# A change to a kernel

A Trainium2 kernel in raw Bass. Each change is traced through the code before it is run; then its result is given, and at the end why.

## The inputs

The reference program's inputs, by name, type and shape:

~~~text
x: float32 [16, 256, 256]
ctx_1024: float32 [16, 120, 256]
mask_BxSxS2_ik1: int32 [16, 256, 120]
L0_xattn_Wq: float32 [256, 256]
L0_xattn_Wkv: float32 [256, 512]
L0_ffn_W1: float32 [8, 256, 1024]
L0_ffn_b1: float32 [8, 1024]
L0_ffn_W2: float32 [8, 1024, 256]
L0_ffn_b2: float32 [8, 256]
L0_ffn_gate_W: float32 [256, 8]
L0_ffn_shared_W: float32 [256, 256]
L0_ffn_shared_b: float32 [256]
L0_ffn_gamma: float32 [256]
L0_ffn_beta: float32 [256]
L1_xattn_Wq: float32 [256, 256]
L1_xattn_Wk: float32 [256, 256]
L1_xattn_Wv: float32 [256, 256]
L1_ffn_weight: float32 [256, 256]
L1_ffn_bias: float32 [256]
~~~

## The kernel

This version passes the check below. Parts that the changes do not touch are left out, as marked.

~~~python
from contextlib import ExitStack
import numpy as np
import concourse.bass as bass
from concourse import mybir
from concourse.bass import IndirectOffsetOnAxis
F32 = mybir.dt.float32
BF16 = mybir.dt.bfloat16
I32 = mybir.dt.int32
U32 = mybir.dt.uint32
ALU = mybir.AluOpType
ACT = mybir.ActivationFunctionType
AX = mybir.AxisListType
P = 128
B, S, D = 16, 256, 256
TOK = B * S
TILES = TOK // P
KC = D // P
CTX = 120
# ... lines 19 to 21 left out
E, HID = 8, 1024
# ... lines 23 to 37 left out
def ge(eng, sem, value):
    if isinstance(value, int) and value <= 0:
        return
    eng.wait_ge(sem, value)
def ge_alone(eng, sem, value, met):
    if isinstance(value, int):
        ge(eng, sem, value)
        return
    eng.lower_val(value)
    eng.wait_ge(*met)
    eng.wait_ge(sem, value)
# ... lines 49 to 51 left out
        if debug is not None and name in debug:
# ... lines 53 to 60 left out
        def sb(name, shape, dt=F32, stack=outer):
            return stack.enter_context(nc.sbuf_tensor(name, shape, dt))
        def sem(name):
            return outer.enter_context(nc.semaphore(name))
# ... lines 65 to 89 left out
def attention_phase(nc, sem, ident, eps_c, shared, logits, w1_sb, s_w1, x, ctx, wq0, wkv0,
                    w1, gate_w, shared_w, shared_b, x2_d, xn2_d):
    st = ExitStack()
    with st:
        def sb(name, shape, dt=F32):
            return st.enter_context(nc.sbuf_tensor(name, shape, dt))
        def ps(name, shape, dt=F32):
            return st.enter_context(nc.psum_tensor(name, shape, dt))
# ... lines 98 to 106 left out
        xnT = sb("a_xnT", [P, KC, S])
# ... lines 108 to 115 left out
        pT = [sb(f"a_probsT{h}", [P, 4, P]) for h in range(2)]
# ... lines 117 to 135 left out
        v_ps = S_ps[0][0:CTX, 0, 0:D]
        k_ps = S_ps[0][:, 0, 0:KC * CTX].rearrange("p (k n) -> p k n", k=KC)
        ctxT_ps = S_ps[0][:, 1, 0:KC * CTX].rearrange("p (k n) -> p k n", k=KC)
# ... lines 139 to 161 left out
        s_v = sem("a_v_ready")
# ... lines 163 to 195 left out
        def exists(n, limit=TILES):
            return not isinstance(n, int) or 0 <= n < limit
        with nc.Block() as block:
            @block.sync
            def _(sp):
# ... lines 201 to 247 left out
                for u in range(2):
                    sp.wait_ge(s_x2st[u], 16 * B)
                    sp.wait_ge(s_xn2st[u], 16 * B)
            @block.gpsimd
            def _(pool):
# ... lines 253 to 273 left out
                def ln1(b):
# ... lines 275 to 283 left out
                    pool.tensor_scalar(a, a, 1.5, None, ALU.add).then_inc(s_nt1, 1)
                    pool.wait_ge(s_nt1, 4 * b + 3)
                    pool.tensor_tensor(a, a, y1[:], ALU.mult).then_inc(s_nt1, 1)
                def ln2(t):
# ... lines 288 to 296 left out
                    pool.tensor_scalar(a, a, 1.5, None, ALU.add).then_inc(s_nt2, 1)
# ... lines 298 to 309 left out
                def body(b):
                    if exists(b + 1, B):
                        ln1(b + 1)
                    if exists(2 * b - 1):
                        ln2(2 * b - 1)
                    if exists(b + 1, B):
                        key_blocks(b + 1)
                    ln2(2 * b)
# ... lines 318 to 320 left out
            def _(pe):
# ... lines 322 to 356 left out
                def scores(u, h):
                    for r in range(2):
                        rows = slice(64 * r, 64 * r + 64)
                        i = pe.matmul(S_ps[h][:, r, 0:4 * CTX], qT[rows, h, u * P:(u + 1) * P],
                                      kbd[rows, h].rearrange("p j c -> p (j c)"),
                                      start=True, stop=True)
                    i.then_inc(s_S, 1)
# ... lines 364 to 370 left out
                def weigh(t, q):
                    pe.wait_ge(s_T, 4 * t + q + 1)
                    for j in range(4):
                        i = pe.matmul(O_ps[VB * j:VB * (j + 1), q * P:(q + 1) * P],
                                      vaug[0:CTX, 4 * q + j, :], pT[q % 2][0:CTX, j, :],
                                      start=True, stop=True, skip_group_check=True)
                    i.then_inc(s_pv, 1)
# ... lines 378 to 402 left out
                def body(b):
                    for u in range(2):
# ... lines 405 to 408 left out
                        else:
                            pe.wait_ge(s_v, b + 1)
# ... lines 411 to 427 left out
                        if u == 0:
                            pe.wait_ge(s_v, b + 1)
# ... lines 430 to 450 left out
            def _(dve):
# ... lines 452 to 473 left out
                def less_max(t, h):
# ... lines 475 to 481 left out
                    dve.tensor_tensor(
                        pr[h][:].rearrange("p (r j) c -> p r j c", r=2), sc,
                        mx[h][:].rearrange("p (r j) -> p r j", r=2).unsqueeze(3)
                        .broadcast_to([P, 2, 4, CTX]), ALU.subtract).then_inc(s_sub, 1)
                def combine(t, u):
# ... lines 487 to 497 left out
                    dve.tensor_tensor(x2[u][:], x2[u][:], xres[u][:], ALU.add).then_inc(s_x2, 1)
                    dve.wait_ge(s_x2, t + 1)
                    dve.bn_stats(bn2[:], x2[u][:]).then_inc(s_bn2, 1)
                    ge_alone(dve, s_bn2, t + 1, (s_sbb, 16))
                    dve.bn_aggr(mv2[:], bn2[:]).then_inc(s_st2, 1)
# ... lines 503 to 534 left out
            def _(act):
# ... lines 536 to 539 left out
                def guess1(b):
                    act.wait_ge(s_st1, b + 1)
                    act.activation(y1[:], mv1[:, :, 1], ACT.Ln, bias=eps_c[:]).then_inc(s_ln1, 1)
                    act.wait_ge(s_ln1, b + 1)
                    act.activation(y1[:], y1[:], ACT.Exp, scale=-0.5).then_inc(s_y1, 1)
                def guess2(t):
                    act.wait_ge(s_st2, t + 1)
                    act.activation(y2[:], mv2[:, 1:2], ACT.Ln, bias=eps_c[:]).then_inc(s_ln2, 1)
                    act.wait_ge(s_ln2, t + 1)
                    act.activation(y2[:], y2[:], ACT.Exp, scale=-0.5).then_inc(s_y2, 1)
                def keep_inputs(b):
                    act.wait_ge(s_xnT_p, b + 1)
                    act.copy(xnT[:], xnT_ps).then_inc(s_xnT, 1)
                    act.wait_ge(s_ctxT_p, b + 1)
                    act.copy(ctxT[:], ctxT_ps).then_inc(s_ctxT, 1)
                def keep_projected(b):
                    act.wait_ge(s_k_p, b + 1)
                    ge(act, s_kbd, b)
                    act.copy(kT[:], k_ps).then_inc(s_k, 1)
                    act.wait_ge(s_q_p, b + 1)
                    act.copy(qT[:], q_ps).then_inc(s_q, 1)
                def keep_values(b):
                    act.wait_ge(s_v_p, b + 1)
                    ge(act, s_pv, 8 * b)
                    act.copy(vaug[0:CTX, :, 0:DH], v_ps.rearrange("p (h v) -> p h v", v=DH)
                             ).then_inc(s_v, 1)
                def exponents(t, h):
                    act.wait_ge(s_sub, 2 * t + h + 1)
                    act.activation(pr[h][:], pr[h][:], ACT.Exp, scale=DH ** -0.5
                                   ).then_inc(s_exp, 1)
# ... lines 570 to 574 left out
                def keep_oT(t):
                    act.wait_ge(s_pv, 4 * t + 4)
                    ge(act, s_ob, t)
                    act.copy(oT[:].rearrange("p q n -> p (q n)"), O_ps[:, :]).then_inc(s_oT, 1)
# ... lines 579 to 618 left out
def routing_phase(nc, sem, w2_sb, w2, s_w2, shared, logits, weights12, gather_idx,
                  scatter_idx, tile_expert, sh_d):
    st = ExitStack()
    with st:
        def sb(name, shape, dt=F32):
            return st.enter_context(nc.sbuf_tensor(name, shape, dt))
        def ps(name, shape, dt=F32):
            return st.enter_context(nc.psum_tensor(name, shape, dt))
# ... lines 627 to 650 left out
        nt = [sb(f"r_ntiles{i}", [P, E]) for i in range(5)]
# ... lines 652 to 669 left out
        s_g = sem("r_shared_gelu")
# ... lines 671 to 678 left out
        s_v = sem("r_onehots_used")
        s_val = sem("r_values_psum")
        with nc.Block() as block:
# ... lines 682 to 701 left out
            def _(dve):
# ... lines 703 to 739 left out
                src = 0
                n = 1
                while n < TILES:
# ... lines 743 to 745 left out
                    src = 1 - src
# ... lines 747 to 753 left out
                while n < E:
                    c = nt[k]
                    dve.tensor_copy(c[:, 0:n], src_n[:, 0:n])
                    done(dve.tensor_tensor(c[:, n:], src_n[:, n:], src_n[:, 0:E - n], ALU.add))
                    src_n, n, k = c, 2 * n, k + 1
                last_tile = src_n
                start = nt[4]
                done(dve.tensor_tensor(start[:], last_tile[:], nt[0][:], ALU.subtract))
                done(dve.tensor_scalar(start[:], start[:], float(P), None, ALU.mult))
                done(dve.tensor_tensor(pos[:], total[:], c_all, ALU.subtract))
                done(dve.tensor_tensor(pos[:], pos[:], W_ps[:].rearrange("p (t e) -> p t e", e=E),
                                       ALU.add))
                done(dve.tensor_tensor(pos[:], pos[:], start[:].unsqueeze(1)
                                       .broadcast_to([P, TILES, E]), ALU.add))
                for k in range(2):
                    done(dve.tensor_tensor(tmp[:], pos[:], oh[k][:], ALU.mult))
                    done(dve.tensor_reduce(posk[:, :, k], tmp[:], AX.X, ALU.add))
# ... lines 771 to 776 left out
                with dve.Fori(0, TILES) as t:
                    for k in range(2):
                        dve.wait_ge(s_v, 2 * t + k + 1)
# ... lines 780 to 787 left out
                done(dve.tensor_tensor(ends[:], last_tile[:].unsqueeze(1).broadcast_to([P, NS, E]),
                                       iota_f[:, 0:NS].unsqueeze(2).broadcast_to([P, NS, E]),
                                       ALU.is_le))
                done(dve.tensor_reduce(te[:], ends[:], AX.X, ALU.add))
# ... lines 792 to 794 left out
                done(dve.scalar_tensor_tensor(out=val[:], in0=V_ps[:, 1, :], scalar=float(2 * P),
                                              in1=val2[:], op0=ALU.mult, op1=ALU.add))
                done(dve.tensor_scalar(val_i[:], val[:], -1.0, 0.0, ALU.add, ALU.max))
# ... lines 798 to 800 left out
                done(dve.tensor_tensor(val2[:], val2[:], val[:], ALU.add))
                done(dve.tensor_scalar(scatter_idx[:, 0:NS], val2[:], -1.0, None, ALU.add))
            @block.scalar
            def _(act):
# ... lines 805 to 809 left out
                for n in range(2):
                    act.activation(shared[:, n * half:(n + 1) * half],
                                   shared[:, n * half:(n + 1) * half], ACT.Gelu).then_inc(s_g, 1)
            @block.tensor
            def _(pe):
# ... lines 815 to 818 left out
                pe.sem_inc(s_v, 2)
# ... lines 820 to 823 left out
                add_values(0, start=True, stop=False).then_inc(s_v, 1)
                pe.wait_ge(s_lo, 2)
                add_values(1, start=False, stop=False).then_inc(s_v, 1)
                with pe.Fori(1, TILES - 1) as t:
                    for k in range(2):
                        pe.wait_ge(s_lo, 2 * t + k + 1)
                        add_values(k, start=False, stop=False).then_inc(s_v, 1)
                pe.wait_ge(s_lo, 2 * TILES - 1)
                add_values(0, start=False, stop=False).then_inc(s_v, 1)
# ... lines 833 to 835 left out
            def _(sp):
                half = TILES // 2
                for n in range(2):
                    sp.wait_ge(s_g, n + 1)
# ... lines 840 to 844 left out
def expert_phase(nc, sem, ident, w1_sb, w2_sb, b1_bc, b2_bc, s_w1, s_w2, s_b12, b1, b2,
                 gather_idx, scatter_idx, tile_expert, xn2_d, y_d):
    st = ExitStack()
    with st:
        def sb(name, shape, dt=F32):
            return st.enter_context(nc.sbuf_tensor(name, shape, dt))
        def ps(name, shape, dt=F32):
            return st.enter_context(nc.psum_tensor(name, shape, dt))
# ... lines 853 to 861 left out
        H_ps = ps("b_H", [P, HID])
        hT_ps = ps("b_hT", [P, HID])
        x_ps = ps("b_xT", [P, D])
        y_ps = ps("b_Y", [P, D])
# ... lines 866 to 877 left out
        s_y = sem("b_y_ready")
# ... lines 879 to 887 left out
        with nc.Block() as block:
# ... lines 889 to 895 left out
            def _(pool):
                def gather(n, i):
                    ge_alone(pool, s_xT_p, n - 1, (s_b12, 32))
                    ge(pool, s_x[i], 8 * (n - i))
                    pool.tensor_copy(gi[i][:], gather_idx[:, bass.ds(n, 1)]).then_inc(s_gi, 1)
                    ge_alone(pool, s_gi, n + 1, (s_b12, 32))
                    pool.indirect_dma_start(xg[i][:], None, xn2_d, IndirectOffsetOnAxis(gi[i][:], 0)
                                            ).then_inc(s_x[i], 16)
                def scatter(n, i):
                    ge_alone(pool, s_y_st[i], 8 * (n - i), (s_b12, 32))
                    pool.tensor_copy(si[i][:], scatter_idx[:, bass.ds(n, 1)]).then_inc(s_si, 1)
                    ge_alone(pool, s_si, n + 1, (s_b12, 32))
                    ge(pool, s_y, n + 1)
# ... lines 909 to 913 left out
                def body(n, i, first, last):
                    if not (isinstance(n, int) and n >= NS - 2):
                        gather(n + 2, i)
                    if not first:
                        scatter(n - 1, 1 - i)
                    if last:
                        scatter(n, i)
# ... lines 921 to 924 left out
            def _(pe):
                def turn_rows(n, i):
                    pe.wait_ge(s_x[i], 8 * (n - i) + 16)
                    ge(pe, s_xT, n)
                    for k in range(KC):
                        j = pe.transpose(x_ps[:, k * P:(k + 1) * P], xg[i][:, k * P:(k + 1) * P],
                                         ident[:])
                    j.then_inc(s_xT_p, 1)
# ... lines 933 to 947 left out
                def second_product(n, e):
                    ge(pe, s_y, n)
# ... lines 950 to 958 left out
                turn_rows(0, 0)
# ... lines 960 to 963 left out
                turn_rows(1, 1)
                def body(n, i, first, last):
# ... lines 966 to 972 left out
                    if not last:
                        first_product(n + 1, 1, e)
                        if not (isinstance(n, int) and n == NS - 2):
                            turn_rows(n + 2, i)
# ... lines 977 to 979 left out
            def _(dve):
                def bias_hidden(n, h, e):
                    dve.wait_ge(s_h_p, 2 * n + h + 1)
                    ge(dve, s_hT_p, 2 * n - 1 + h)
                    dve.tensor_tensor(hid[:, h * HH:(h + 1) * HH], H_ps[:, h * HH:(h + 1) * HH],
                                      b1_bc[:, bass.ds(e * HID + h * HH, HH)], ALU.add
# ... lines 986 to 991 left out
                def finish(n, i, e):
                    dve.wait_ge(s_y_p, n + 1)
                    ge(dve, s_y_st[i], 8 * (n - i))
                    dve.tensor_tensor(y[i][:], y_ps[:], b2_bc[:, bass.ds(e * D, D)], ALU.add
                                      ).then_inc(s_y, 1)
# ... lines 997 to 1003 left out
                def body(n, i, first, last):
                    keep_hiddenT(n, 0)
                    keep_hiddenT(n, 1)
                    if not last:
                        e = expert_of(n + 1)
                        bias_hidden(n + 1, 0, e)
                        bias_hidden(n + 1, 1, e)
                    finish(n, i, expert_of(n))
                tiles(dve, body)
            @block.scalar
            def _(act):
# ... lines 1015 to 1018 left out
                def keep_rowsT(n):
                    act.wait_ge(s_xT_p, n + 1)
                    ge(act, s_h_p, 2 * n)
                    act.copy(xT[:], x_ps[:]).then_inc(s_xT, 1)
# ... lines 1023 to 1026 left out
                def body(n, i, first, last):
                    if not last:
                        gelu(n + 1, 0)
                        gelu(n + 1, 1)
                        if not (isinstance(n, int) and n == NS - 2):
                            keep_rowsT(n + 2)
                tiles(act, body)
def second_phase(nc, sem, ident, eps_c, weights12, x2_d, sh_d, y_d, ctx, mask, gamma, beta,
                 wq1, wk1, wv1, ffn_w, ffn_b, out):
    st = ExitStack()
    with st:
        def sb(name, shape, dt=F32):
            return st.enter_context(nc.sbuf_tensor(name, shape, dt))
        def ps(name, shape, dt=F32):
            return st.enter_context(nc.psum_tensor(name, shape, dt))
        T2 = [P, 2, D]
# ... lines 1043 to 1048 left out
        fw = sb("c_fw", T2)
        fwd = sb("c_fwd", T2)
# ... lines 1051 to 1053 left out
        fb = sb("c_fb", [P, D])
        yk = [sb(f"c_yk{i}", [P, 2, 2, D]) for i in range(2)]
        sh = [sb(f"c_sh{i}", T2) for i in range(2)]
        x2 = [sb(f"c_x2_{i}", T2) for i in range(2)]
        w12 = [sb(f"c_w12_{i}", [P, 2, 2]) for i in range(2)]
        acc = sb("c_acc", T2)
        nrm = sb("c_nrm", T2)
        x3 = [sb(f"c_x3_{i}", T2) for i in range(2)]
# ... lines 1062 to 1069 stand in the diff
        bias = sb("c_bias", [P, 2, CTX])
        z = sb("c_z", [P, 2, CTX])
        nmax = sb("c_nmax", [P, 2])
        pr = sb("c_probs", [P, 2, CTX])
        psum_ = sb("c_prob_sum", [P, 2])
        rs = sb("c_rs", [P, 2])
        pT = sb("c_probsT", [P, 2, P])
        x4 = [sb(f"c_x4_{i}", T2) for i in range(2)]
        xn4 = sb("c_xn4", T2)
# ... lines 1079 to 1081 left out
        vq = sb("c_vq", T2)
        ex = sb("c_exp", T2)
        mg = sb("c_magic", T2)
        sq = sb("c_shifted", T2)
# ... lines 1086 to 1102 stand in the diff
        ctxT_ps = kv_ps[:, 0:KC * CTX].rearrange("p (k c) -> p k c", k=KC)
        v_ps = kv_ps[0:CTX, D:2 * D]
        g_ps = ps("c_g_ps", [P, KC, CTX])
        zp_ps = ps("c_zp_ps", [P, 512])
        z_ps = zp_ps[:, 0:2 * CTX].rearrange("p (u c) -> p u c", u=2)
        pT_ps = zp_ps[0:CTX, 256:512].rearrange("p (u n) -> p u n", u=2)
        o_ps = ps("c_o_ps", T2)
        xdT_ps = ps("c_xdT_ps", [P, 2, KC, P])
        f_ps = ps("c_f_ps", T2)
        s_w = sem("c_attention_weights")
        s_fw = sem("c_ffn_weight")
        s_vec = sem("c_vectors")
# ... lines 1115 to 1128 left out
        s_ctxT_p = sem("c_ctxT_psum")
        s_ctxT = sem("c_ctxT_ready")
        s_g_p = sem("c_g_psum")
        s_g = sem("c_g_ready")
        s_v_p = sem("c_v_psum")
        s_v = sem("c_v_ready")
# ... lines 1135 to 1140 left out
        s_z_p = sem("c_z_psum")
        s_z1 = sem("c_z_kept")
        s_z2 = sem("c_z_masked")
        s_mx = sem("c_max_ready")
        s_e = sem("c_probs_ready")
        s_pT_p = sem("c_probsT_psum")
        s_pT = sem("c_probsT_ready")
# ... lines 1148 to 1153 stand in the diff
        s_vq = sem("c_vq_ready")
        s_ex = sem("c_exponents")
        s_mg = sem("c_magic_ready")
        s_sq = sem("c_shifted_ready")
# ... lines 1158 to 1161 left out
        s_f_p = sem("c_ffn_psum")
        s_x4b = sem("c_x4_bias")
        s_o = sem("c_out_ready")
# ... lines 1165 to 1176 stand in the diff
        def block_maxima(dve, src, n):
            dve.tensor_reduce(am[:], src.rearrange("p u (g c) -> p (u g) c", c=BLK), AX.X,
                              ALU.max, apply_absolute_value=True).then_inc(s_am, 1)
        def scales(dve, n):
            dve.wait_ge(s_am, n + 1)
            ge(dve, s_xd, n)
            dve.tensor_scalar(sc[:], am[:], 1.0 / QMAX, TINY, ALU.mult, ALU.max
                              ).then_inc(s_sc, 1)
        def reciprocal_scales(dve, n):
            dve.wait_ge(s_sc, n + 1)
            dve.reciprocal(rsc[:], sc[:]).then_inc(s_rsc, 1)
        def blocks(a):
            return a[:].rearrange("p u (g c) -> p (u g) c", c=BLK)
        def per_block(a):
            return a[:].unsqueeze(2).broadcast_to([P, 2 * NB, BLK])
        def to_blocks(pool, src, n):
            pool.wait_ge(s_rsc, n + 1)
            ge(pool, s_sq, n)
            pool.tensor_tensor(blocks(vq), src, per_block(rsc), ALU.mult).then_inc(s_vq, 1)
        def exponents(dve, n):
            dve.wait_ge(s_vq, n + 1)
            dve.tensor_scalar(ex[:].bitcast(U32), vq[:].bitcast(U32), 0x7F800000, None,
                              ALU.bitwise_and).then_inc(s_ex, 1)
        def magic(dve, n):
            dve.wait_ge(s_ex, n + 1)
            dve.tensor_scalar(mg[:], ex[:], 1.0, ROUND3, ALU.max, ALU.mult).then_inc(s_mg, 1)
        def shift(dve, n):
            dve.wait_ge(s_mg, n + 1)
            dve.scalar_tensor_tensor(out=sq[:], in0=vq[:], scalar=TIE, in1=mg[:], op0=ALU.add,
                                     op1=ALU.add).then_inc(s_sq, 1)
        def shift_back(dve, n):
            dve.wait_ge(s_sq, n + 1)
            dve.tensor_tensor(rq[:], sq[:], mg[:], ALU.subtract).then_inc(s_rq, 1)
        def scale_back(dve, dst, n):
# ... lines 1211 to 1234 stand in the diff
            pool.tensor_scalar(c, g["mv"][:, :, 1], EPS, -0.5, ALU.add, ALU.mult
                               ).then_inc(g["s_nt"], 1)
            pool.wait_ge(g["s_nt"], 5 * n + 1)
            pool.tensor_tensor(a, a, c, ALU.mult).then_inc(g["s_nt"], 1)
            ge_alone(pool, g["s_nt"], 5 * n + 2, (s_vec, 48))
            pool.tensor_scalar(a, a, 1.5, None, ALU.add).then_inc(g["s_nt"], 1)
            pool.wait_ge(g["s_nt"], 5 * n + 3)
# ... lines 1242 to 1253 stand in the diff
                def rows(a, b):
                    return a[bass.ds(b * S, S), :].rearrange("(u p) d -> p u d", p=P)
                def load(n, i):
# ... lines 1257 to 1261 left out
                    sp.dma_start(sh[i][:], rows(sh_d, n)).then_inc(s_sh[i], 16)
                    ge(sp, s_x3, n - 1)
                    sp.dma_start(x2[i][:], rows(x2_d, n)).then_inc(s_x2[i], 16)
                def load_attention(n, i):
                    ge(sp, s_ctxT_p, n - 1)
                    sp.dma_start(ctx_t[i][0:CTX, :], ctx[bass.ds(n, 1)]
# ... lines 1268 to 1273 left out
                for dst, src in ((gam, gamma), (bet, beta), (fb, ffn_b)):
                    sp.dma_start(dst[:], src.partition_broadcast(P)).then_inc(s_vec, 16)
                load_attention(0, 0)
                for dst, src in ((wk, wk1), (wq, wq1), (wv, wv1)):
                    sp.dma_start(dst[:], src.rearrange("(k p) n -> p k n", p=P)).then_inc(s_w, 16)
                def body(n, i):
# ... lines 1280 to 1288 stand in the diff
            def _(pool):
                def keep_weights(n, i):
                    ge(pool, s_a2, n - 1)
                    pool.tensor_copy(w12[i][:], weights12[:, bass.ds(2 * n, 2), :]
                                     ).then_inc(s_w12, 1)
                def add_beta(n, i):
                    pool.wait_ge(s_x2[i], 8 * (n - i) + 16)
                    if isinstance(n, int) and n == 0:
                        pool.wait_ge(s_vec, 48)
                    pool.tensor_tensor(x2[i][:], x2[i][:],
# ... lines 1299 to 1305 stand in the diff
                    ge_alone(pool, s_keep, n + 1, (s_vec, 48))
                    pool.tensor_scalar(bias[:], keep[:], -MASKED, MASKED, ALU.mult, ALU.add
# ... lines 1308 to 1336 stand in the diff
                def add_second(n, i):
                    dve.wait_ge(s_a1, n + 1)
                    for u in range(2):
                        a = dve.scalar_tensor_tensor(out=acc[:, u, :], in0=yk[i][:, u, 1, :],
                                                     scalar=w12[i][:, u, 1:2], in1=acc[:, u, :],
                                                     op0=ALU.mult, op1=ALU.add)
                    a.then_inc(s_a2, 1)
                def add_shared(n, i):
                    dve.wait_ge(s_a2, n + 1)
                    dve.wait_ge(s_sh[i], 8 * (n - i) + 16)
                    dve.scalar_tensor_tensor(out=acc[:], in0=sh[i][:], scalar=0.5, in1=acc[:],
                                             op0=ALU.mult, op1=ALU.add).then_inc(s_acc, 1)
# ... lines 1349 to 1355 stand in the diff
                    ge(dve, s_mb, n)
                    dve.tensor_scalar(keep[:], mk[i][:], 0.0, None, ALU.not_equal
                                      ).then_inc(s_keep, 1)
                def scaled(n):
                    dve.wait_ge(s_z_p, n + 1)
                    ge(dve, s_e, n)
                    dve.scalar_tensor_tensor(out=z[:], in0=z_ps, scalar=float(D) ** -0.5,
                                             in1=keep[:], op0=ALU.mult, op1=ALU.mult
                                             ).then_inc(s_z1, 1)
                def masked(n):
                    dve.wait_ge(s_z1, n + 1)
                    dve.wait_ge(s_mb, n + 1)
                    dve.tensor_tensor(z[:], z[:], bias[:], ALU.add).then_inc(s_z2, 1)
# ... lines 1369 to 1371 left out
                def probs_sums(n):
                    dve.wait_ge(s_e, n + 1)
                    dve.reciprocal(rs[:], psum_[:]).then_inc(s_rs, 1)
                def attended(n, i):
# ... lines 1376 to 1392 stand in the diff
                reciprocal_scales(dve, 0)
                exponents(dve, 0)
                magic(dve, 0)
                shift(dve, 0)
# ... lines 1397 to 1458 stand in the diff
                def keep_xnT(n):
                    act.wait_ge(s_xnT_p, n + 1)
                    ge(act, s_z_p, n)
                    act.copy(xnT[:], xnT_ps[:]).then_inc(s_xnT, 1)
                def keep_context(n):
# ... lines 1464 to 1476 stand in the diff
                    ge(act, s_rs, n)
                    for u in range(2):
                        a = act.activation(pr[:, u, :], z[:, u, :], ACT.Exp, bias=nmax[:, u:u + 1],
                                           accum_out=psum_[:, u:u + 1])
                    a.then_inc(s_e, 1)
                def keep_probsT(n):
                    act.wait_ge(s_pT_p, n + 1)
                    ge(act, s_o_p, n)
                    act.copy(pT[0:CTX], pT_ps).then_inc(s_pT, 1)
                def keep_xdT(n):
                    act.wait_ge(s_xdT_p, n + 2)
                    ge(act, s_f_p, n)
                    act.copy(xdT[:], xdT_ps[:]).then_inc(s_xdT, 1)
                load_exp_and_log(nc, act)
                act.wait_ge(s_wT_p, 1)
                act.copy(wkT[:], xnT_ps[:]).then_inc(s_wT, 1)
                act.wait_ge(s_wT_p, 2)
                act.copy(wqT[:], w_ps[:]).then_inc(s_wT, 1)
# ... lines 1495 to 1532 stand in the diff
                def turn_quantised(src, n):
                    pe.wait_ge(s_xd, n + 1)
                    if isinstance(n, int) and n == 1:
                        pe.wait_ge(s_wdT, 1)
                    elif not isinstance(n, int) or n > 1:
                        pe.wait_ge(s_xdT, n - 1)
                    for u in range(2):
                        for k in range(KC):
                            j = pe.transpose(xdT_ps[:, u, k, :], src[:, u, k * P:(k + 1) * P],
                                             ident[:])
                    j.then_inc(s_xdT_p, 1)
                def linear(n):
                    pe.wait_ge(s_xdT, n + 1)
                    ge(pe, s_o, n)
                    for u in range(2):
                        for k in range(KC):
                            j = pe.matmul(f_ps[:, u, :], xdT[:, u, k, :], wdT[:, k, :],
                                          start=(k == 0), stop=(k == KC - 1))
                    j.then_inc(s_f_p, 1)
                def turn_weights(dst, src):
                    for m in range(KC):
                        for k in range(KC):
                            j = pe.transpose(dst[:, m, k * P:(k + 1) * P],
                                             src[:, k, m * P:(m + 1) * P], ident[:])
                    j.then_inc(s_wT_p, 1)
                def weights_product():
                    pe.wait_ge(s_wT, 2)
                    for k in range(KC):
                        for m in range(KC):
                            j = pe.matmul(o_ps[:, k, :], wkT[:, m, k * P:(k + 1) * P],
                                          wqT[:, m, :], start=(m == 0), stop=(m == KC - 1))
                    j.then_inc(s_kq_p, 1)
                def turn_context(n, i):
                    pe.wait_ge(s_ctx[i], 8 * (n - i) + 16)
                    ge(pe, s_ctxT, n)
                    for k in range(KC):
                        j = pe.transpose(ctxT_ps[:, k, :], ctx_t[i][0:CTX, k * P:(k + 1) * P],
# ... lines 1570 to 1576 stand in the diff
                            j = pe.transpose(xnT_ps[:, k, u * P:(u + 1) * P],
                                             xn3[:, u, k * P:(k + 1) * P], ident[:])
                    j.then_inc(s_xnT_p, 1)
                def project(n):
# ... lines 1581 to 1583 left out
                    ge(pe, s_g, n)
                    for m in range(KC):
                        for k in range(KC):
                            j = pe.matmul(g_ps[:, m, :], wkq[:, k, m * P:(m + 1) * P],
                                          ctxT[:, k, :], start=(k == 0), stop=(k == KC - 1))
                    j.then_inc(s_g_p, 1)
                    ge(pe, s_v, n)
                    for k in range(KC):
# ... lines 1592 to 1604 stand in the diff
                    pe.wait_ge(s_e, n + 1)
                    ge(pe, s_pT, n)
# ... lines 1607 to 1618 stand in the diff
                turn_weights(xnT_ps, wk)
# ... lines 1620 to 1641 stand in the diff
        "L0_ffn_shared_b", "L0_ffn_gamma", "L0_ffn_beta", "L1_xattn_Wq", "L1_xattn_Wk",
        "L1_xattn_Wv", "L1_ffn_weight", "L1_ffn_bias"]
def kernel(**inputs):
# ... lines 1645 to 1656 left out
    return r.results[0]["result"].reshape(B, S, D)
~~~

## The check

Each version is built for the chip and then run in the instruction-level simulator with its race detector on. The run must end, and the outputs must be finite and agree with the reference within bounds. A version can fail by a data race, a semaphore race, a deadlock, NaN or inf, wrong values, a read of memory that it has not written, or a refusal by the build. The simulator fills memory that was never written with NaN and refuses most reads of bytes that still belong to an earlier tile. The race detector takes semaphore waits and drains, with what follows from them, as order. Queue order serves between TensorE's matmuls and transposes, except in the row-tile case below; on another engine it does not order a compute instruction's write after an earlier compute instruction's read, whatever the distance. It also counts as data races, when nothing orders them, two engines on one PSUM bank and 32-partition quadrant, reads included; two matmuls from different row tiles of one tiling mode into one bank and quadrant; and two Pool instructions in which different Q7 cores both read or both write the same 16 partitions, the cores being counted from each operand's start partition. A wait on an engine's compute instruction covers its earlier compute instructions. Most reads of SBUF or PSUM bytes last written under another tensor's name are refused, padding included.

## Change 1, to the kernel above

~~~diff
--- before.py
+++ after.py
@@ -1062,8 +1062,8 @@
         xn3 = sb("c_xn3", T2)
         ctx_t = [sb(f"c_ctx{i}", [P, D]) for i in range(2)]
         ctxT = sb("c_ctxT", [P, KC, CTX])
-        gT = sb("c_gT", [P, KC, CTX])
-        vv = sb("c_v", [P, D])
+        gT = [sb(f"c_gT{i}", [P, KC, CTX]) for i in range(2)]
+        vv = [sb(f"c_v{i}", [P, D]) for i in range(2)]
         xnT = sb("c_xnT", [P, KC, S])
         mk = [sb(f"c_mask{i}", [P, 2, CTX], I32) for i in range(2)]
         keep = sb("c_keep", [P, 2, CTX])
@@ -1086,17 +1086,17 @@
         rq = sb("c_rounded", T2)
         xd = sb("c_xd", T2)
         xdT = sb("c_xdT", [P, 2, KC, P])
-        x4b = sb("c_x4b", T2)
+        x4b = [sb(f"c_x4b{i}", T2) for i in range(2)]
         o = sb("c_out", T2)
         ln = {}
-        for n in ("l", "m", "q"):
-            ln[n] = dict(bn=sb(f"c_{n}bn", [P, 2, 6]), mv=sb(f"c_{n}mv", [P, 2, 2]),
-                         y=sb(f"c_{n}y", [P, 2]), nt=sb(f"c_{n}nt", [P, 2, 2]),
-                         nb=sb(f"c_{n}nb", [P, 2]),
-                         s_st=sem(f"c_{n}_stats"),
-                         s_y=sem(f"c_{n}_guess"), s_nt=sem(f"c_{n}_newton"),
-                         s_n=sem(f"c_{n}_normalised"))
-        L, M, Q = ln["l"], ln["m"], ln["q"]
+        for n, cols in (("l", 2), ("r", 4)):
+            ln[n] = dict(bn=sb(f"c_{n}bn", [P, cols, 6]), mv=sb(f"c_{n}mv", [P, cols, 2]),
+                         y=sb(f"c_{n}y", [P, cols]), nt=sb(f"c_{n}nt", [P, cols, 2]),
+                         nb=sb(f"c_{n}nb", [P, cols]),
+                         s_y=sem(f"c_{n}_guess"), s_nt=sem(f"c_{n}_newton"))
+        L, R = ln["l"], ln["r"]
+        s_st = {g: sem(f"c_{g}_stats") for g in ("l", "x3", "x4")}
+        s_n = {g: sem(f"c_{g}_normalised") for g in ("l", "x3", "x4")}
         xnT_ps = ps("c_xnT_ps", [P, KC, S])
         w_ps = ps("c_w_ps", [P, KC, D])
         kv_ps = ps("c_kv_ps", [P, 512])
@@ -1148,6 +1148,7 @@
         s_o_p = sem("c_attn_psum")
         s_rs = sem("c_rs_ready")
         s_x4 = sem("c_x4_ready")
+        s_mv = sem("c_norms_cleared")
         s_am = sem("c_amax_ready")
         s_sc = sem("c_scale_ready")
         s_rsc = sem("c_rscale_ready")
@@ -1165,12 +1166,12 @@
         s_ost = sem("c_out_stored")
         s_wdT = sem("c_wdT_ready")
         def batches(eng, body):
-            for n in range(4):
+            for n in range(5):
                 body(n, n % 2)
             with eng.Fori(0, (B - 6) // 2) as g:
-                body(2 * g + 4, 0)
                 body(2 * g + 5, 1)
-            for n in range(B - 2, B + 3):
+                body(2 * g + 6, 0)
+            for n in range(B - 1, B + 4):
                 body(n, n % 2)
         def exists(n):
             return not isinstance(n, int) or 0 <= n < B
@@ -1211,24 +1212,22 @@
             dve.wait_ge(s_rq, n + 1)
             ge(dve, s_xdT_p, n)
             dve.tensor_tensor(blocks(dst), blocks(rq), per_block(sc), ALU.mult).then_inc(s_xd, 1)
-        def stats(dve, g, src, n):
+        def stats(dve, g, col, of, src):
             for u in range(2):
-                i = dve.bn_stats(g["bn"][:, u, :], src[:, u, :])
-            i.then_inc(g["s_st"], 1)
-        def mean_var(dve, g, n):
-            ge_alone(dve, g["s_st"], 2 * n + 1, (s_vec, 48))
+                i = dve.bn_stats(g["bn"][:, col + u, :], src[:, u, :])
+            i.then_inc(s_st[of], 1)
+        def mean_var(dve, g, col, of, n):
+            ge_alone(dve, s_st[of], 2 * n + 1, (s_vec, 48))
             for u in range(2):
-                i = dve.bn_aggr(g["mv"][:, u, :], g["bn"][:, u, :])
-            i.then_inc(g["s_st"], 1)
+                i = dve.bn_aggr(g["mv"][:, col + u, :], g["bn"][:, col + u, :])
+            i.then_inc(s_st[of], 1)
         def guess(act, g, n):
-            act.wait_ge(g["s_st"], 2 * n + 2)
             act.activation(g["y"][:], g["mv"][:, :, 1], ACT.Ln, bias=eps_c[:]
                            ).then_inc(g["s_y"], 1)
             act.wait_ge(g["s_y"], 2 * n + 1)
             act.activation(g["y"][:], g["y"][:], ACT.Exp, scale=-0.5).then_inc(g["s_y"], 1)
         def newton(pool, g, n):
             a, c = g["nt"][:, :, 0], g["nt"][:, :, 1]
-            ge(pool, g["s_n"], n)
             pool.wait_ge(g["s_y"], 2 * n + 2)
             pool.tensor_tensor(a, g["y"][:], g["y"][:], ALU.mult)
             pool.tensor_scalar(g["nb"][:], g["mv"][:, :, 0], -1.0, None, ALU.mult)
@@ -1242,12 +1241,13 @@
             pool.tensor_tensor(a, a, g["y"][:], ALU.mult).then_inc(g["s_nt"], 1)
             pool.wait_ge(g["s_nt"], 5 * n + 4)
             pool.tensor_tensor(g["nb"][:], a, g["nb"][:], ALU.mult).then_inc(g["s_nt"], 1)
-        def normalise(act, g, dst, src, n):
+        def normalise(act, g, col, of, dst, src, n):
             act.wait_ge(g["s_nt"], 5 * n + 5)
             for u in range(2):
                 i = act.activation(dst[:, u, :], src[:, u, :], ACT.Identity,
-                                   bias=g["nb"][:, u:u + 1], scale=g["nt"][:, u, 0:1])
-            i.then_inc(g["s_n"], 1)
+                                   bias=g["nb"][:, col + u:col + u + 1],
+                                   scale=g["nt"][:, col + u, 0:1])
+            i.then_inc(s_n[of], 1)
         with nc.Block() as block:
             @block.sync
             def _(sp):
@@ -1280,9 +1280,9 @@
                     if exists(n + 1):
                         load(n + 1, 1 - i)
                         load_attention(n + 1, 1 - i)
-                    if exists(n - 3):
-                        sp.wait_ge(s_o, n - 2)
-                        sp.dma_start(rows(out, n - 3), o[:]).then_inc(s_ost, 16)
+                    if exists(n - 4):
+                        sp.wait_ge(s_o, n - 3)
+                        sp.dma_start(rows(out, n - 4), o[:]).then_inc(s_ost, 16)
                 batches(sp, body)
                 sp.wait_ge(s_ost, 16 * B)
             @block.gpsimd
@@ -1299,7 +1299,7 @@
                                        bet[:].unsqueeze(1).broadcast_to(T2), ALU.add
                                        ).then_inc(s_x2b, 1)
                 def times_gamma(n):
-                    pool.wait_ge(L["s_n"], n + 1)
+                    pool.wait_ge(s_n["l"], n + 1)
                     pool.tensor_tensor(nrm[:], nrm[:], gam[:].unsqueeze(1).broadcast_to(T2),
                                        ALU.mult).then_inc(s_gm, 1)
                 def mask_bias(n):
@@ -1308,29 +1308,31 @@
                                        ).then_inc(s_mb, 1)
                 def add_bias(n, i):
                     pool.wait_ge(s_x4, n + 1)
-                    ge(pool, s_o, n)
-                    pool.tensor_tensor(x4b[:], x4[i][:], fb[:].unsqueeze(1).broadcast_to(T2),
+                    ge(pool, s_o, n - 1)
+                    pool.tensor_tensor(x4b[i][:], x4[i][:], fb[:].unsqueeze(1).broadcast_to(T2),
                                        ALU.add).then_inc(s_x4b, 1)
+                pool.memset(R["mv"][:], 1.0).then_inc(s_mv, 1)
                 keep_weights(0, 0)
                 to_blocks(pool, blocks(fw), 0)
+                add_beta(0, 0)
                 def body(n, i):
                     if exists(n + 1):
                         keep_weights(n + 1, 1 - i)
                     if exists(n - 1):
                         mask_bias(n - 1)
                     if exists(n):
-                        add_beta(n, i)
+                        ge(pool, s_n["l"], n)
                         newton(pool, L, n)
+                        times_gamma(n)
                     if exists(n - 2):
                         to_blocks(pool, blocks(xn4), n - 1)
-                    if exists(n):
-                        times_gamma(n)
-                    if exists(n - 2):
                         add_bias(n - 2, i)
-                    if exists(n):
-                        newton(pool, M, n)
-                    if exists(n - 1):
-                        newton(pool, Q, n - 1)
+                    if exists(n + 1):
+                        add_beta(n + 1, 1 - i)
+                    if exists(n) or exists(n - 1):
+                        ge(pool, s_n["x3"], n)
+                        ge(pool, s_n["x4"], n - 1)
+                        newton(pool, R, n)
                 batches(pool, body)
             @block.vector
             def _(dve):
@@ -1349,7 +1351,7 @@
                 def residual(n, i):
                     dve.wait_ge(s_gm, n + 1)
                     dve.wait_ge(s_x2b, n + 1)
-                    ge(dve, M["s_n"], n - 1)
+                    ge(dve, s_n["x3"], n - 1)
                     dve.tensor_tensor(x3[i][:], nrm[:], x2[i][:], ALU.add).then_inc(s_x3, 1)
                 def mark(n, i):
                     dve.wait_ge(s_mk[i], 8 * (n - i) + 16)
@@ -1376,17 +1378,16 @@
                     dve.wait_ge(s_rs, n + 1)
                     dve.wait_ge(s_o_p, n + 1)
                     ge(dve, s_x4b, n - 1)
-                    ge(dve, Q["s_n"], n)
                     for u in range(2):
                         a = dve.scalar_tensor_tensor(out=x4[i][:, u, :], in0=o_ps[:, u, :],
                                                      scalar=rs[:, u:u + 1], in1=x3[i][:, u, :],
                                                      op0=ALU.mult, op1=ALU.add)
                     a.then_inc(s_x4, 1)
-                def finish(n):
+                def finish(n, i):
                     dve.wait_ge(s_f_p, n + 1)
                     dve.wait_ge(s_x4b, n + 1)
                     ge(dve, s_ost, 16 * n)
-                    dve.tensor_tensor(o[:], x4b[:], f_ps[:], ALU.add).then_inc(s_o, 1)
+                    dve.tensor_tensor(o[:], x4b[i][:], f_ps[:], ALU.add).then_inc(s_o, 1)
                 dve.wait_ge(s_fw, 16)
                 block_maxima(dve, fw[:], 0)
                 scales(dve, 0)
@@ -1397,62 +1398,61 @@
                 shift_back(dve, 0)
                 scale_back(dve, fwd, 0)
                 dve.wait_ge(s_vec, 48)
+                dve.wait_ge(s_mv, 1)
                 def body(n, i):
                     if exists(n):
                         add_second(n, i)
-                    if exists(n - 3):
-                        finish(n - 3)
+                    if exists(n - 4):
+                        finish(n - 4, i)
                     if exists(n):
                         add_shared(n, i)
-                    if exists(n - 2):
-                        dve.wait_ge(Q["s_n"], n - 1)
-                        block_maxima(dve, xn4[:], n - 1)
+                    if exists(n - 3):
+                        exponents(dve, n - 2)
                     if exists(n):
                         dve.wait_ge(s_acc, n + 1)
-                        stats(dve, L, acc, n)
-                    if exists(n - 2):
-                        scales(dve, n - 1)
+                        stats(dve, L, 0, "l", acc)
+                    if exists(n - 3):
+                        magic(dve, n - 2)
                     if exists(n):
-                        mean_var(dve, L, n)
-                    if exists(n - 2):
-                        reciprocal_scales(dve, n - 1)
+                        mean_var(dve, L, 0, "l", n)
+                    if exists(n - 3):
+                        shift(dve, n - 2)
+                        shift_back(dve, n - 2)
+                        scale_back(dve, xd, n - 2)
                     if exists(n - 1):
                         scaled(n - 1)
                         masked(n - 1)
-                    if exists(n - 2):
-                        exponents(dve, n - 1)
+                    if exists(n):
+                        mark(n, i)
                     if exists(n - 1):
                         row_maxima(n - 1)
                     if exists(n - 2):
-                        magic(dve, n - 1)
-                    if exists(n):
-                        mark(n, i)
-                    if exists(n - 2):
-                        shift(dve, n - 1)
+                        dve.wait_ge(s_n["x4"], n - 1)
+                        block_maxima(dve, xn4[:], n - 1)
+                        scales(dve, n - 1)
+                        reciprocal_scales(dve, n - 1)
                     if exists(n):
                         residual(n, i)
-                    if exists(n - 2):
-                        shift_back(dve, n - 1)
+                    if exists(n - 1):
+                        probs_sums(n - 1)
                     if exists(n):
                         dve.wait_ge(s_x3, n + 1)
-                        stats(dve, M, x3[i], n)
-                    if exists(n - 2):
-                        scale_back(dve, xd, n - 1)
+                        stats(dve, R, 0, "x3", x3[i])
+                    if exists(n - 1):
+                        attended(n - 1, 1 - i)
                     if exists(n):
-                        mean_var(dve, M, n)
+                        mean_var(dve, R, 0, "x3", n)
                     if exists(n - 1):
-                        probs_sums(n - 1)
-                        attended(n - 1, 1 - i)
                         dve.wait_ge(s_x4, n)
-                        stats(dve, Q, x4[1 - i], n - 1)
-                        mean_var(dve, Q, n - 1)
+                        stats(dve, R, 2, "x4", x4[1 - i])
+                        mean_var(dve, R, 2, "x4", n - 1)
                 batches(dve, body)
             @block.scalar
             def _(act):
                 def scale_first(n, i):
                     act.wait_ge(s_w12, n + 1)
                     act.wait_ge(s_yk[i], 8 * (n - i) + 16)
-                    ge(act, L["s_n"], n)
+                    ge(act, s_n["l"], n)
                     for u in range(2):
                         a = act.mul(acc[:, u, :], yk[i][:, u, 0, :], w12[i][:, u, 0:1])
                     a.then_inc(s_a1, 1)
@@ -1464,13 +1464,13 @@
                     act.wait_ge(s_ctxT_p, n + 1)
                     ge(act, s_v_p, n)
                     act.copy(ctxT[:], ctxT_ps).then_inc(s_ctxT, 1)
-                def keep_projected(n):
+                def keep_projected(n, i):
                     act.wait_ge(s_g_p, n + 1)
-                    ge(act, s_z_p, n)
-                    act.copy(gT[:], g_ps[:]).then_inc(s_g, 1)
+                    ge(act, s_z_p, n - 1)
+                    act.copy(gT[i][:], g_ps[:]).then_inc(s_g, 1)
                     act.wait_ge(s_v_p, n + 1)
-                    ge(act, s_o_p, n)
-                    act.copy(vv[0:CTX, :], v_ps).then_inc(s_v, 1)
+                    ge(act, s_o_p, n - 1)
+                    act.copy(vv[i][0:CTX, :], v_ps).then_inc(s_v, 1)
                 def exps(n):
                     act.wait_ge(s_mx, n + 1)
                     ge(act, s_pT_p, n)
@@ -1495,38 +1495,40 @@
                 act.wait_ge(s_kq_p, 1)
                 act.copy(wkq[:], o_ps[:]).then_inc(s_kq, 1)
                 scale_first(0, 0)
+                keep_context(0)
                 act.wait_ge(s_xdT_p, 1)
                 act.copy(wdT[:].rearrange("p k (u n) -> p u k n", u=2), xdT_ps[:]
                          ).then_inc(s_wdT, 1)
                 def body(n, i):
                     if exists(n - 1):
                         ge(act, s_xnT_p, n - 1)
-                        normalise(act, M, xn3, x3[1 - i], n - 1)
+                        normalise(act, R, 0, "x3", xn3, x3[1 - i], n - 1)
+                    if exists(n):
+                        act.wait_ge(s_st["l"], 2 * n + 2)
+                        guess(act, L, n)
+                    if exists(n - 1):
+                        keep_xnT(n - 1)
                     if exists(n - 2):
                         ge(act, s_vq, n - 1)
-                        normalise(act, Q, xn4, x4[i], n - 2)
-                    if exists(n - 1):
-                        keep_xnT(n - 1)
+                        normalise(act, R, 2, "x4", xn4, x4[i], n - 1)
                     if exists(n):
-                        guess(act, L, n)
-                        keep_context(n)
-                    if exists(n):
+                        keep_projected(n, i)
                         ge(act, s_x3, n)
-                        normalise(act, L, nrm, acc, n)
+                        normalise(act, L, 0, "l", nrm, acc, n)
                     if exists(n - 1):
                         exps(n - 1)
-                    if exists(n - 1):
                         keep_probsT(n - 1)
-                    if exists(n):
-                        keep_projected(n)
+                    if exists(n - 3):
+                        keep_xdT(n - 3)
                     if exists(n + 1):
                         scale_first(n + 1, 1 - i)
-                    if exists(n - 2):
-                        keep_xdT(n - 2)
+                        keep_context(n + 1)
                     if exists(n):
-                        guess(act, M, n)
+                        act.wait_ge(s_st["x3"], 2 * n + 2)
                     if exists(n - 1):
-                        guess(act, Q, n - 1)
+                        act.wait_ge(s_st["x4"], 2 * n)
+                    if exists(n) or exists(n - 1):
+                        guess(act, R, n)
                 batches(act, body)
             @block.tensor
             def _(pe):
@@ -1570,7 +1572,7 @@
                                          ident[0:CTX, 0:CTX])
                     j.then_inc(s_ctxT_p, 1)
                 def turn_rows(n):
-                    pe.wait_ge(M["s_n"], n + 1)
+                    pe.wait_ge(s_n["x3"], n + 1)
                     ge(pe, s_xnT, n)
                     for k in range(KC):
                         for u in range(2):
@@ -1592,13 +1594,13 @@
                         j = pe.matmul(v_ps, ctxT[:, k, :], wv[:, k, :],
                                       start=(k == 0), stop=(k == KC - 1))
                     j.then_inc(s_v_p, 1)
-                def scores(n):
+                def scores(n, i):
                     pe.wait_ge(s_g, n + 1)
                     pe.wait_ge(s_xnT, n + 1)
                     ge(pe, s_z1, n)
                     for u in range(2):
                         for k in range(KC):
-                            j = pe.matmul(z_ps[:, u, :], xnT[:, k, u * P:(u + 1) * P], gT[:, k, :],
+                            j = pe.matmul(z_ps[:, u, :], xnT[:, k, u * P:(u + 1) * P], gT[i][:, k, :],
                                           start=(k == 0), stop=(k == KC - 1))
                     j.then_inc(s_z_p, 1)
                 def turn_probs(n):
@@ -1607,12 +1609,12 @@
                     for u in range(2):
                         j = pe.transpose(pT_ps[:, u, :], pr[:, u, :], ident[:])
                     j.then_inc(s_pT_p, 1)
-                def weigh(n):
+                def weigh(n, i):
                     pe.wait_ge(s_pT, n + 1)
                     pe.wait_ge(s_v, n + 1)
                     ge(pe, s_x4, n)
                     for u in range(2):
-                        j = pe.matmul(o_ps[:, u, :], pT[0:CTX, u, :], vv[0:CTX, :],
+                        j = pe.matmul(o_ps[:, u, :], pT[0:CTX, u, :], vv[i][0:CTX, :],
                                       start=True, stop=True)
                     j.then_inc(s_o_p, 1)
                 pe.wait_ge(s_w, 48)
@@ -1620,22 +1622,23 @@
                 turn_weights(w_ps, wq)
                 weights_product()
                 turn_quantised(fwd, 0)
+                turn_context(0, 0)
                 def body(n, i):
-                    if exists(n - 1):
-                        turn_rows(n - 1)
-                    if exists(n):
-                        turn_context(n, i)
-                    if exists(n - 1):
-                        scores(n - 1)
                     if exists(n):
                         project(n)
                     if exists(n - 1):
+                        turn_rows(n - 1)
+                        scores(n - 1, 1 - i)
+                    if exists(n - 3):
+                        turn_quantised(xd, n - 2)
+                    if exists(n - 1):
                         turn_probs(n - 1)
+                    if exists(n + 1):
+                        turn_context(n + 1, 1 - i)
                     if exists(n - 1):
-                        weigh(n - 1)
-                    if exists(n - 2):
-                        turn_quantised(xd, n - 1)
-                        linear(n - 2)
+                        weigh(n - 1, 1 - i)
+                    if exists(n - 3):
+                        linear(n - 3)
                 batches(pe, body)
 _INS = ["x", "ctx_1024", "mask_BxSxS2_ik1", "L0_xattn_Wq", "L0_xattn_Wkv", "L0_ffn_W1",
         "L0_ffn_b1", "L0_ffn_W2", "L0_ffn_b2", "L0_ffn_gate_W", "L0_ffn_shared_W",
~~~

### Trace

1. Hunks in order.
- `gT`, `vv`, `x4b` become two-slot lists.
- Norm groups l, m, q become L (2 columns) and R (4 columns: x3 in 0:2, x4 in 2:4). `s_st` and `s_n` are keyed l/x3/x4. New semaphore `s_mv`.
- `batches`: 0..4 unrolled, loop 5..14, tail 15..19.
- `stats`, `mean_var`, `normalise` take `col`. `guess` loses its `s_st` wait and `newton` its `s_n` wait; callers now carry them.
- SP stores batch n-4.
- Pool: `memset` of `R["mv"]`, `add_beta` one batch early, `add_bias` waits `s_o` n-1, one merged `newton(R)`.
- DVE: `attended` loses `ge(Q["s_n"], n)`; `finish` at n-4; quantise tail at n-3; reordered.
- ACT: `keep_projected` slots and waits n-1; `keep_context` early; reordered.
- PE: `turn_context` early; `project(n)` first; `turn_quantised(xd, n-2)`, `linear(n-3)`.

2. Loop. `Fori(0, 5)` gives 2g+5 (i=1) and 2g+6 (i=0), covering 5..14, parity right. Inside it `exists` is always true: n-4 ≥ 1, n+1 ≤ 15. The tail ends at 19, storing batch 15; 16 stores meet `16 * B`.

3. Group R counts. `guess(R, n)` and `newton(R, n)` run for n=0..16. `normalise(R, 0, "x3", …, n-1)` and `normalise(R, 2, "x4", …, n-1)` in body n both wait `s_nt ≥ 5n`, which is newton n-1; that covers x3 of batch n-1 and x4 of batch n-2. Newton n waits `s_n["x3"] ≥ n` (incremented in ACT body n) and `s_n["x4"] ≥ n-1` (batch n-2, body n). At n=16: 16 and 15, both reachable. At n=0 columns 2:4 of `mv` hold the memset 1.0; order to ACT runs `s_mv` → DVE → `s_st["x3"] ≥ 2`. Ln(1+eps) is finite.

4. Overwrites of `R["mv"]` and `R["y"]`. `mean_var(R, 0, "x3", n)` must follow newton n-1's reads. DVE waits `s_gm ≥ n+1` in `residual(n)`; `times_gamma(n)` follows `newton(R, n-1)` on Pool, and a wait covers earlier instructions. At body 16 there is no residual; `mean_var(R, 2, "x4", 15)` follows `dve.wait_ge(s_n["x4"], 15)`, whose normalise waited `s_nt ≥ 80`, newton 15 complete. `guess(R, n)` writes `y` after ACT's own wait on `s_nt ≥ 5n`. Closed.

5. The removed wait in `attended(m)`: does the write of `x4[i]` overtake normalise of batch m-2? In body m+1 DVE first passes `dve.wait_ge(s_n["x4"], n - 1)` = m, which includes batch m-1. `add_bias(m-2)` is covered by `s_x4b ≥ m-1`.

6. Slots. `gT[i]` at n waits `s_z_p ≥ n-1` (scores n-2, same slot); `vv[i]` waits `s_o_p ≥ n-1`; `x4b[i]` waits `s_o ≥ n-1` (finish n-2). `finish(n-4, i)`, `scores(n-1, 1-i)`, `weigh(n-1, 1-i)` match the writers' parity. `x3[i]`: `residual(n)` against `attended(n-2)` on DVE is ordered by the `s_x4` wait of body n-1.

7. Quantise chain, index q = batch+1. `scales(q)` waits `s_xd ≥ q`, incremented by `scale_back(q-1)` earlier in the same body. `block_maxima(q)` rewrites `am` after `scales(q-1)`, which DVE awaited through `s_sc`. `to_blocks(q)` waits `s_sq ≥ q`, shift q-1. `exponents(q)` rewrites `ex` after the `s_mg` wait; `magic(q)` rewrites `mg` after the `s_rq` wait; `shift_back(q)` rewrites `rq` read by `scale_back(q-1)`, covered by `s_xd ≥ q` in `scales(q)`. `scale_back(q)` waits `s_xdT_p ≥ q`, turn q-1, one PE body earlier. ACT's `ge(act, s_vq, n-1)` is `to_blocks(n-2)` from Pool body n-1.

8. Cycle search, body n. PE `project(n)` needs `keep_context(n)` (ACT body n-1) and `s_g ≥ n` (body n-1). `scores(n-1)` needs `keep_xnT(n-1)`, behind `guess(L, n)`, which needs DVE `mean_var(L, n)`; before it DVE needs `finish(n-4)` (linear and `add_bias` from earlier bodies) and `exponents(n-2)` (Pool body n-1). `normalise(L, n)` needs `newton(L, n)`, early in Pool body n. `exps(n-1)` needs `row_maxima`, before `residual`. `to_blocks(n-1)` needs `reciprocal_scales(n-1)`, which needs `s_n["x4"]` early in ACT body n; `times_gamma(n)` precedes it, so `residual(n)` is not blocked. `add_beta(n+1)` needs SP's load, gated by `s_x3 ≥ n`. `keep_context(n+1)` needs `turn_context(n+1)`, before `weigh`. Prologue: `keep_context(0)` waits for `turn_context(0, 0)`, behind `turn_quantised(fwd, 0)`, which needs DVE and, through `s_vq`, Pool's `to_blocks` of `fw`. No cycle appears.

9. `kv_ps` is one 2 KiB bank holding `ctxT_ps` and `v_ps`. The Trainium skill, PSUM — Partial Sum Buffer, says two engines on one bank and quadrant collide even on disjoint columns. PE `turn_context(n+1)` writes the bank; ACT's `act.copy(vv[i]…, v_ps)` of batch n reads it. The printed waits are `s_ctx` and `s_ctxT ≥ n+1`, which precedes that copy. But `turn_probs(n-1)` comes first and waits `s_e ≥ n`; `exps(n-1)` follows `keep_projected(n)` on ACT, so n ≥ 1 is covered.

10. Body n=0 on PE. `exists(-1)` is false, so `turn_rows`, `scores`, `turn_probs` drop out. PE runs `project(0)`, then `turn_context(1, 1)`, whose waits are `s_ctx[1] ≥ 16` and `s_ctxT ≥ 1` (`keep_context(0)`, prologue). In `project(0)`, `ge(pe, s_v, 0)` and `ge(pe, s_g, 0)` return at once; lines 1581 to 1583 are left out, and they stand before `s_v_p` is incremented, so they cannot cover a copy that waits on it. ACT's `keep_projected(0, 0)` waits `s_v_p ≥ 1` and reads `v_ps` (partitions 0:120). The transposes into `ctxT_ps` come after that increment, so ACT's wait does not cover them; ACT's other waits before it (`s_st["l"]`, `s_g_p ≥ 1`, `s_o_p` skipped) reach no later PE instruction. PE waits on nothing from that copy. A TensorE write and a ScalarE read share the `kv_ps` bank and quadrants unordered.

11. Remaining banks. `project(n)` writing `v_ps` against `keep_context(n)`'s read depends on the left-out lines; the v matmuls need `ctxT`. `keep_context(n+1)` waits `s_v_p ≥ n+1`. `zp_ps`: `scores(n)` against `keep_probsT(n-1)` is covered by `s_xnT ≥ n+1`; `turn_probs` against `scaled` through `s_e`. `xdT_ps`: `turn_quantised(xd, 1)` waits `s_wdT`; later ones `s_xdT ≥ q-1`. SBUF grows about 4 KiB per partition and PSUM is unchanged.

12. Weighing. Steady-state trips, counts and slots close. The one open place is the first body: `turn_context(1, 1)` writes the `kv_ps` bank while `keep_projected(0, 0)` reads `v_ps`, with no semaphore path either way, on every schedule. The expected first failure is a PSUM bank race.

Verdict before the run: it fails with a data race (chance of passing: 10 in 100).

### Result

The version failed with a data race.

~~~text
PsumBankConflict: PSUM bank conflict (core 0): Activation READ(c_kv_ps) and the earlier PE WRITE(c_kv_ps) both use PSUM bank 2, partitions 0-31, and nothing orders them: the earlier instruction is PE instruction #3318 and engine Activation is only synchronized with PE instructions through #3316.
Prior Instruction I-5562 :  PE Matmult out=[dt.float32@c_kv_ps_set+120:[[512, 128], [1, 120]]] in=[dt.float32@ident_set:[[128, 120], [1, 120]], dt.float32@c_ctx1_set+128:[[256, 120], [1, 128]]] start_tensor_calc=True stop_tensor_calc=True is_transpose=True tile_size=(128, 128) tile_position=(0, 0)  update:S[c_ctxT_psum]++1
Current Instruction I-5107 : ACT TensorCopy wait:S[c_v_psum]>=1 out=[dt.float32@c_v0_set:[[256, 120], [1, 256]]] in=[dt.float32@c_kv_ps_set+256:[[512, 120], [1, 256]]]  update:S[c_v_ready]++1
~~~

## Trying a fix

Step 10 found this fault: Activation's READ of `c_kv_ps` is `keep_projected(0, 0)`, covered only through PE #3316; the `c_ctx1` transpose is PE #3318. `turn_context(n, i)` must itself wait for the value copy of batch n-1, `s_v >= n`, since `turn_probs` is absent in body 0.

~~~diff
--- before.py
+++ after.py
@@ -1568,4 +1568,5 @@
                     pe.wait_ge(s_ctx[i], 8 * (n - i) + 16)
                     ge(pe, s_ctxT, n)
+                    ge(pe, s_v, n)
                     for k in range(KC):
                         j = pe.transpose(ctxT_ps[:, k, :], ctx_t[i][0:CTX, k * P:(k + 1) * P],
~~~

`turn_context(1, 1)` now follows `keep_projected(0, 0)`, which needs `project(0)` and the statistics of group L, not a later PE instruction, so no cycle appears. In later bodies `turn_probs` already implies the wait, and the prologue call with n = 0 skips it. No count or space changes. The remaining risk is a second fault that this early race hid, perhaps at a left-out line; the other printed slots and banks appear ordered. Chance of passing: 87 in 100.

The patched version passed the check.

The run confirms that the added wait closes the reported conflict and that no second fault stood behind it; the patched version was not run on a chip. The patch cures the fault. `ge(pe, s_v, n)` adds order only for the call in body 0, and gives up the overlap of batch 1's context transposes with batch 0's value copy. The same wait could stand in PE's `body`, before `turn_context(n + 1, 1 - i)`.

## Why change 1 failed

The deciding rule comes from the message and from the Trainium skill, PSUM — Partial Sum Buffer: bank and quadrant count, so disjoint columns give no protection.

In the passing kernel `turn_context(n, i)` ran in body n, before `project(n)`. It sat behind `turn_rows(n - 1)`, whose normalise follows `keep_projected(n - 1)` on ScalarE, and that wait covered the copy.

By the same page, an overlap on a chip raises `PSUM_COLLISION` and can give the reader wrong data (not run).

The trace in hindsight. Step 10 decided it, and step 9 supplied the bank rule and the `s_e` cover for n ≥ 1; both hold.

Steps 10 and 11 touched the left-out start of `project`. Step 10 used it only to say that nothing there can cover the copy, and the message confirms the gap. Step 11 left `project(n)` against `keep_context(n)` open. The patched version keeps both in the `kv_ps` bank and passed, so the check found that pair ordered; the lines that order it are not printed.

To carry over. When a software pipeline moves a TensorE write earlier into a PSUM bank that another engine still reads or writes in the same quadrant, at whatever columns, run the first trip with the guarded steps removed. An order borrowed from a neighbouring step's wait is absent where that step does not exist.
